# A change to a kernel

A Trainium2 kernel in Tile for eight cores. Each change is traced through the code before it is run; then its result is given, and at the end why.

## The inputs

From the reference program:

~~~python
kernel_name = 'mk_decoder_postln_d1_seqx_r8_706d42'
~~~

The reference program's inputs, by name, type and shape, before any split over the cores:

~~~text
x: bfloat16 [4, 256, 256]
ctx_1024: bfloat16 [4, 256, 128]
L0_attn_Wq: bfloat16 [2048, 256]
L0_attn_Wk: bfloat16 [1024, 256]
L0_attn_Wv: bfloat16 [1024, 256]
L0_attn_Wo: bfloat16 [256, 2048]
L0_attn_q_norm_w: bfloat16 [128]
L0_attn_k_norm_w: bfloat16 [128]
L0_xattn_in_proj_w: bfloat16 [256, 128]
L0_xattn_conv_w: bfloat16 [256, 1, 4]
L0_xattn_conv_b: bfloat16 [256]
L0_xattn_x_proj_w: bfloat16 [40, 256]
L0_xattn_dt_proj_w: bfloat16 [256, 8]
L0_xattn_dt_proj_b: bfloat16 [256]
L0_xattn_A_log: bfloat16 [256, 16]
L0_xattn_D: bfloat16 [256]
L0_ffn_c_fc: bfloat16 [256, 1024]
L0_ffn_c_proj: bfloat16 [256, 1024]
~~~

## The kernel

This version passes the check below. Parts that the changes do not touch are left out, as marked.

~~~python
import contextlib
from concourse import bass, mybir
from concourse.masks import make_identity
A = mybir.ActivationFunctionType
O = mybir.AluOpType
AX = mybir.AxisListType
E = mybir.EngineType
BF = mybir.dt.bfloat16
F32 = mybir.dt.float32
ALL = ("core_a", "core_b", "hbm")
MAGIC = 12582912.0
NEG = -1.0e30
def input_shard_spec():
    return {
        "ctx_1024": (("core_a", "core_b"), None, None),
        "L0_attn_Wq": (ALL, None),
        "L0_attn_Wk": (ALL, None),
        "L0_attn_Wv": (ALL, None),
        "L0_attn_Wo": (None, ALL),
        "L0_xattn_dt_proj_w": ("hbm", None),
        "L0_xattn_dt_proj_b": ("hbm",),
# ... lines 22 to 33 stand in the diff
            if k in self.last_w:
                deps.add(self.last_w[k])
        for k in w:
            if k in self.last_w:
                deps.add(self.last_w[k])
            deps.update(self.readers.get(k, ()))
        deps.discard(i)
        for k in r:
            self.readers.setdefault(k, []).append(i)
        for k in w:
            self.last_w[k] = i
            self.readers[k] = []
# ... lines 46 to 65 stand in the diff
        for k, us in self.users.items():
# ... lines 67 to 99 stand in the diff
                f.remove(min(f))
            for k in of.get(i, ()):
                rel[k] = max(rel.get(k, 0.0), fin[i])
                left[k] -= 1
                if not left[k]:
                    free[k.tag].append(rel[k])
            for j in succ[i]:
                pend[j] -= 1
# ... lines 108 to 115 stand in the diff
    def __call__(self):
        if self.tile is None:
            self.tile = self.make()
        return self.tile
def kernel(tc, ins, outs):
    nc = tc.nc
    V, S, P, T, Y = nc.vector, nc.scalar, nc.gpsimd, nc.tensor, nc.sync
    out = outs[0]
    groups = [list(range(8))]
    plan = Plan({"mm": 2, "tp": 2, "S": 2, "av": 2})
    op = plan.op
    with tc.sbuf_pool(name="c", bufs=1) as cp, tc.psum_pool(name="ps", bufs=2) as pp, contextlib.ExitStack() as stack:
        def ct(shape, dt, name):
            return cp.tile(shape, dt, name=name)
        cnt = [0]
        def psum(tag, shape=(128, 512), dt=F32):
            cnt[0] += 1
            nm = f"{tag}{cnt[0]}"
            return Ps(tag, lambda: pp.tile(list(shape), dt, name=nm, tag=tag))
        def mm():
            return psum("mm")
        def tp():
            return psum("tp", (128, 1024), BF)
        def sp():
            return psum("S")
        def avp():
            return psum("av")
        PC = 0.55
        def pe(cols, fn, r, w, **k):
            op("PE", cols, fn, r, w, **k)
        ident = ct([128, 128], BF, "ident")
        negm = ct([128, 128], BF, "negm")
        ones_b = ct([128, 512], BF, "ones_b")
        ones_f = ct([128, 128], F32, "ones_f")
# ... lines 150 to 153 left out
        xt = ct([128, 8, 256], BF, "xt")
        x_rows = ins["x"].rearrange("b s d -> (b s) d")
        x_flat = x_rows.rearrange("(t p) d -> p t d", p=128)
        wk = ct([128, 256], BF, "wk")
        wv = ct([128, 256], BF, "wv")
        wq = ct([128, 2, 256], BF, "wq")
        wo = ct([128, 2, 256], BF, "wo")
        cx = ct([128, 2, 128], BF, "cx")
        wi = ct([128, 2, 128], BF, "wi")
        cw = ct([128, 2, 4], BF, "cw")
# ... lines 164 to 169 left out
        fc = ct([128, 2, 1024], BF, "fc")
        fp = ct([128, 2, 1024], BF, "fp")
# ... lines 172 to 181 left out
        load(S, "wq", wq[:], ins["L0_attn_Wq"].rearrange("(t p) d -> p t d", p=128), 5000)
        load(Y, "xt1", xt[:, 4:8, :], x_flat[:, 4:8, :], 5500)
        load(S, "wv", wv[:], ins["L0_attn_Wv"][:, :], 5500)
        S.preload_act_table_set("natural_log_exp_and_others")
        load(P, "cbr", cbr[:], ins["L0_xattn_conv_b"].rearrange("(o p) -> o p", o=1), 4500)
        load(P, "xpw", xpw[:], ins["L0_xattn_x_proj_w"][:, :], 5000)
        load(P, "dtw", dtw[:, 0:8], ins["L0_xattn_dt_proj_w"][:, :], 5500)
        load(P, "dtw8", dtw[:, 8:9], ins["L0_xattn_dt_proj_b"].rearrange("(p o) -> p o", o=1), 6000)
# ... lines 190 to 193 left out
        load(Y, "wo", wo[:], ins["L0_attn_Wo"].rearrange("(t p) d -> p t d", p=128), 8000)
        P.memset(negm[:], 0.0)
        P.affine_select(
# ... lines 197 to 199 left out
        pidp = P.partition_id()
        load(P, "xo", xo[:], x_rows[bass.ds(pidp * 128, 128), :], 9000)
        load(P, "fc", fc[:], ins["L0_ffn_c_fc"].rearrange("(t p) h -> p t h", p=128), 12000)
        load(P, "fp", fp[:], ins["L0_ffn_c_proj"].rearrange("(t p) h -> p t h", p=128), 13000)
        V.memset(ones_f[:], 1.0)
# ... lines 205 to 207 left out
        V.memset(dtl[:], 1.0)
        xih = ct([128, 2, 259], BF, "xih")
        xil = ct([128, 2, 259], BF, "xil")
        V.memset(xih[:, :, 0:3], 0.0)
        V.memset(xil[:, :, 0:3], 0.0)
# ... lines 213 to 225 stand in the diff
                yield cc
        p0 = tp()
        def f():
            for t in range(2):
                T.transpose(p0()[:, t * 128:(t + 1) * 128], cx[:, t, :], ident[:])
        pe(140, f, ("cx",), (p0,))
        def f():
            for t in range(2):
# ... lines 234 to 246 stand in the diff
                T.matmul(xps()[:, t * 256:(t + 1) * 256], cwT[:, 256 + t * 128:256 + (t + 1) * 128], cwT[:, 0:256],
                         start=True, stop=True)
        pe(280, f, ("cwT",), (xps,))
        op("A", 478, lambda: S.copy(xih[:, :, 3:259], xps()[:].rearrange("p (t l) -> p t l", t=2)), (xps,), ("xih",))
        op("V", 602, lambda: V.tensor_tensor(xil[:, :, 3:259], xps()[:].rearrange("p (t l) -> p t l", t=2),
                                             xih[:, :, 3:259], O.subtract), (xps, "xih"), ("xil",))
# ... lines 253 to 256 left out
        def conv(t, i, w):
            o = vps()[:, t * 256:(t + 1) * 256]
            if i == 0:
                T.matmul(o, cbr[0:1, t * 128:(t + 1) * 128], ones_b[0:1, 0:256], start=True, stop=False)
            for k in range(4):
                T.matmul(o, dg[:, t, k, :], w[:, t, k:k + 256], start=False, stop=(k == 3 and i == 1))
        for t in range(2):
            pe(700, lambda t=t: conv(t, 0, xih), (f"dg{t}", "xih", "cbr"), (vps,))
            pe(560, lambda t=t: conv(t, 1, xil), (f"dg{t}", "xil"), (vps,))
        va = ct([128, 512], F32, "va")
        vb = ct([128, 512], F32, "vb")
        op("V", 598, lambda: V.tensor_scalar(va[:], vps()[:], -40.0, None, op0=O.max), (vps,), ("va",))
        op("A", 520, lambda: S.activation(va[:], va[:], A.Exp, scale=-1.0), ("va",), ("va",))
        op("A", 520, lambda: S.activation(vb[:], va[:], A.Ln, bias=1.0), ("va",), ("vb",))
        op("A", 520, lambda: S.activation(va[:], vb[:], A.Exp, scale=-1.0), ("vb",), ("va",))
        op("V", 602, lambda: V.tensor_tensor(u[:].rearrange("p t l -> p (t l)"), vps()[:], va[:], O.mult),
           (vps, "va"), ("u",))
        op("V", 335, lambda: V.tensor_copy(uh[:], u[:]), ("u",), ("uh",))
        op("P", 1105, lambda: P.tensor_tensor(ul[:], u[:], uh[:], O.subtract), ("u", "uh"), ("ul",))
        uo = ct([128, 256], F32, "uo")
        op("V", 202, lambda: V.tensor_copy(uo[:], u[:, bass.ds(hv, 1), :].rearrange("p o l -> p (o l)")),
# ... lines 278 to 286 left out
        op("V", 106, lambda: V.tensor_copy(xpT[:].rearrange("p t e -> p (t e)"), p1()[:, 0:80]), (p1,), ("xpT",))
        op("V", 198, lambda: V.tensor_copy(dtT[:], p1()[0:9, 128:256]), (p1,), ("dtT",))
        xp_ps = sp()
        for w_, nm in ((uh, "uh"), (ul, "ul")):
# ... lines 291 to 296 left out
        op("V", 331, lambda: V.tensor_copy(bc[:], xp_ps()[0:32, 0:256]), (xp_ps,), ("bc",))
# ... lines 298 to 302 left out
        op("V", 331, lambda: V.tensor_copy(dtl[0:8, :], dl_ps()[0:8, 0:256]), (dl_ps,), ("dtl",))
        bcd = nc.dram_tensor("bcd", [32, 256], BF)
        BC = ct([128, 32, 256], BF, "BC")
        op("Y", 600, lambda: Y.dma_start(out=bcd[:, :], in_=bc[:]), ("bc",), ("bcd",), lat=2000)
        for i in range(4):
            for o, nm in ((0, "B"), (16, "C")):
                def f(i=i, o=o):
                    Y.dma_start(
                        out=BC[:, o + i * 4:o + (i + 1) * 4, :].rearrange("p n l -> p (n l)"),
                        in_=bcd[o + i * 4:o + (i + 1) * 4, :].rearrange("n l -> (n l)").unsqueeze(0).to_broadcast([128, 1024]))
                op("Y", 900, f, ("bcd",), (f"{nm}{i}",), lat=2200)
        dbf = ct([128, 1], F32, "dbf")
        op("P", 125, lambda: P.tensor_copy(dbf[:], db[:]), ("db",), ("dbf",))
        dps = sp()
        pe(600, lambda: T.matmul(dps()[:, 0:256], dtT[:], dtl[:], start=True, stop=True), ("dtT", "dtl"), (dps,))
# ... lines 318 to 323 left out
        dtu = ct([128, 256], BF, "dtu")
        op("A", 264, lambda: S.activation(sa[:], dps()[:, 0:256], A.Abs), (dps,), ("sa",))
        op("A", 307, lambda: S.activation(sb[:], sa[:], A.Exp, scale=-1.0), ("sa",), ("sb",))
        op("A", 307, lambda: S.activation(sc[:], sb[:], A.Ln, bias=1.0), ("sb",), ("sc",))
        op("V", 202, lambda: V.tensor_scalar(s1[:], sb[:], 1.0 / 3.0, -0.5, op0=O.mult, op1=O.add), ("sb",), ("s1",))
        op("V", 202, lambda: V.tensor_scalar(sm[:], sb[:], 2.0 ** -8, None, op0=O.is_lt), ("sb",), ("sm",))
        op("V", 335, lambda: V.tensor_tensor(s1[:], s1[:], sb[:], O.mult), ("sb", "s1"), ("s1",))
        op("V", 335, lambda: V.scalar_tensor_tensor(s1[:], s1[:], 1.0, sb[:], op0=O.add, op1=O.mult), ("sb", "s1"), ("s1",))
        op("V", 335, lambda: V.copy_predicated(sc[:], sm[:], s1[:]), ("sm", "s1", "sc"), ("sc",))
        op("V", 396, lambda: V.scalar_tensor_tensor(dt[:], dps()[:, 0:256], 0.0, sc[:], op0=O.max, op1=O.add),
           (dps, "sc"), ("dt",))
        op("V", 335, lambda: V.tensor_tensor(dtu[:], dt[:], uo[:], O.mult), ("dt", "uo"), ("dtu",))
        Af = ct([128, 16], F32, "Af")
        op("A", 107, lambda: S.activation(Af[:], al[:], A.Exp), ("al",), ("Af0",))
        op("V", 77, lambda: V.tensor_scalar(Af[:], Af[:], -1.0, None, op0=O.mult), ("Af0",), ("Af",))
        wkT = ct([128, 2, 128], BF, "wkT")
        wvT = ct([128, 2, 128], BF, "wvT")
# ... lines 341 to 368 stand in the diff
        op("P", 150, lambda: P.tensor_scalar(wkq[:], qkf[:, 0:1], qkf[:, 1:2], 128.0 ** -0.5, op0=O.mult, op1=O.mult),
           ("qkf",), ("wkq",))
        kT = ct([128, 1024], BF, "kT")
        qT = ct([128, 2, 1024], BF, "qT")
        rq = ct([128, 8, 2], F32, "rq")
        for g in range(2):
            sl = slice(g * 512, (g + 1) * 512)
            ps = mm()
            def f(ps=ps, sl=sl):
                for k in range(2):
                    T.matmul(ps()[:], wkT[:, k, :], xT[:, k, sl], start=(k == 0), stop=(k == 1))
            pe(560, f, ("wkT", f"xT{g}0", f"xT{g}1"), (ps,))
            kr = ct([128, 512], BF, f"kr{g}")
# ... lines 382 to 398 stand in the diff
                def f(ps=ps, h=h, sl=sl):
# ... lines 400 to 410 stand in the diff
                    for h in range(2):
                        T.matmul(sq()[:, t * 2 + h:t * 2 + h + 1], qsqs[h][:, t * 128:(t + 1) * 128], ones_b[:, 0:1],
                                 start=True, stop=True)
            pe(500, f, (f"qsq{g}0", f"qsq{g}1"), (sq,))
            ql = ct([128, 8], F32, f"ql{g}")
            op("A", 151, lambda sq=sq, ql=ql: S.activation(ql[:], sq()[:, 0:8], A.Ln, scale=1.0 / 128, bias=eps6[:]),
               (sq,), (f"ql{g}",))
            op("A", 100, lambda ql=ql, g=g: S.activation(rq[:, g * 4:(g + 1) * 4, :].rearrange("p t h -> p (t h)"), ql[:],
                                                          A.Exp, scale=-0.5), (f"ql{g}",), (f"rq{g}",))
            ps = mm()
            def f(ps=ps, g=g):
                for t in range(4):
                    for k in range(2):
                        T.matmul(ps()[:, t * 128:(t + 1) * 128], xT[:, k, g * 512 + t * 128:g * 512 + (t + 1) * 128],
# ... lines 425 to 438 stand in the diff
            g = b // 2
            for qt in range(2):
                t = b * 2 + qt
                s_ps = sp()
                def f(s_ps=s_ps, qt=qt, t=t, b=b):
                    sv = s_ps()[:].rearrange("p (h k) -> p h k", h=2)
                    for h in range(2):
                        T.matmul(sv[:, h, :], qT[:, h, t * 128:(t + 1) * 128], kT[:, b * 256:(b + 1) * 256],
                                 start=True, stop=(qt == 0))
                        if qt == 1:
                            T.matmul(sv[:, h, 128:256], ident[:], negm[:], start=False, stop=True)
                pe(280 + qt * 140, f, (f"qT{g}0", f"qT{g}1", f"kT{g}"), (s_ps,))
# ... lines 451 to 454 left out
                op("V", 598, lambda s_ps=s_ps, mx=mx: V.reduce_max(mx[:], s_ps()[:].rearrange("p (h k) -> p h k", h=2),
                                                                  axis=AX.X), (s_ps,), (f"mx{t}",))
                op("V", 71, lambda mx=mx, nb=nb, t=t: V.scalar_tensor_tensor(nb[:], mx[:], -1.0, rq[:, t, :], op0=O.mult,
                                                                             op1=O.mult),
                   (f"mx{t}", f"rq{g}"), (f"nb{t}",))
                for h in range(2):
                    op("A", 451, lambda s_ps=s_ps, h=h, t=t, pr=pr, nb=nb: S.activation(
                        pr[:, h, :], s_ps()[:, h * 256:(h + 1) * 256], A.Exp, bias=nb[:, h:h + 1],
                        scale=rq[:, t, h:h + 1]), (s_ps, f"nb{t}"), (f"pr{m}{h}",))
                PT = ring["PT"][m]
                pt = tp()
                for h in range(2):
                    def f(h=h, pr=pr, pt=pt):
                        for j in range(2):
                            o = j * 256 + h * 128
# ... lines 470 to 476 stand in the diff
                        for j in range(2):
                            T.matmul(av()[:, h * 129:(h + 1) * 129], PT[:, j, h, :], vt[:, b * 2 + j, :],
                                     start=(j == 0), stop=(j == 1))
                pe(300, f, (f"PT{m}", f"vt{g}"), (av,))
                ri = ct([128, 2], F32, f"ri{t}")
                an = ring["an"][m]
                op("V", 77, lambda av=av, ri=ri: V.reciprocal(
                    ri[:], av()[:, 0:258].rearrange("p (h e) -> p h e", h=2)[:, :, 128:129].rearrange("p h o -> p (h o)")),
                    (av,), (f"ri{t}",))
                op("V", 335, lambda av=av, ri=ri, an=an: V.tensor_tensor(
                    an[:], av()[:, 0:258].rearrange("p (h e) -> p h e", h=2)[:, :, 0:128],
                    ri[:].unsqueeze(2).to_broadcast([128, 2, 128]), O.mult), (av, f"ri{t}"), (f"an{m}",))
                at = psum("mm", (128, 1024), BF)
                ao = ring["ao"][m]
                def f(an=an, at=at):
                    for h in range(2):
# ... lines 493 to 505 stand in the diff
        def f():
            c = cc1["c"]
# ... lines 508 to 514 stand in the diff
        op("P", 300, f, ("cc1", "rbuf"), ("cc2",))
        hs = ct([128, 16, 256], BF, "hs")
        dBu = ct([128, 16, 256], BF, "dBu")
        hC = ct([128, 16, 256], BF, "hC")
        for i in range(8):
            n0 = i * 2
            for n in range(n0, n0 + 2):
# ... lines 522 to 533 stand in the diff
                dBu[:, n0:n0 + 2, :].rearrange("p n l -> p (n l)"), 0.0, O.mult, O.add),
                (f"dA{n0}", f"dA{n0 + 1}", f"dBu{n0}", f"dBu{n0 + 1}"), (f"hs{i}",))
            op("P", 1107, lambda n0=n0: P.tensor_tensor(hC[:, n0:n0 + 2, :], hs[:, n0:n0 + 2, :],
                                                        BC[:, 16 + n0:16 + n0 + 2, :], O.mult),
               (f"hs{i}", f"C{i // 2}"), (f"hC{i}",))
        yp = mm()
        for i in range(8):
            def f(i=i):
                for n in range(i * 2, i * 2 + 2):
                    T.matmul(yp()[:, 0:256], ident[:], hC[:, n, :], start=(n == 0), stop=(n == 15))
            pe(280, f, (f"hC{i}", "cc1"), (yp,))
        ysb = ct([128, 256], F32, "ysb")
        op("V", 396, lambda: V.scalar_tensor_tensor(ysb[:], uo[:], dbf[:], yp()[:, 0:256], op0=O.mult, op1=O.add),
           (yp, "uo", "dbf"), ("ysb",))
        def ln_stats(src, r, name):
# ... lines 549 to 553 left out
            op("V", 70, lambda: V.bn_aggr(mv[:], st[:]), (name + "st",), (name + "mv",))
            op("A", 188, lambda: S.activation(lt[:], mv[:, 1:2], A.Ln, bias=eps5[:]), (name + "mv",), (name + "lt",))
            op("A", 94, lambda: S.activation(rs[:], lt[:], A.Exp, scale=-0.5), (name + "lt",), (name + "rs",))
            return mv, rs
        xr = sp()
# ... lines 559 to 565 stand in the diff
        x1 = ct([128, 256], F32, "x1")
        ge = ct([128, 256], F32, "ge")
        gl = ct([128, 256], F32, "gl")
        gs = ct([128, 256], F32, "gs")
        x1b = ct([128, 256], BF, "x1b")
        xy = ct([128, 256], F32, "xy")
        gg = ct([128, 4, 256], BF, "gg")
        op("V", 70, lambda: V.tensor_scalar(nr[:, 0:1], rs1[:], -1.0, None, op0=O.mult), ("l1rs",), ("nr0",))
        op("V", 70, lambda: V.tensor_tensor(nr[:, 1:2], mv1[:, 0:1], rs1[:], O.mult), ("l1rs", "l1mv"), ("nr1",))
        op("A", 451, lambda: S.activation(ge[:], xr()[:, 0:256], A.Exp, scale=nr[:, 0:1], bias=nr[:, 1:2]),
           (xr, "nr0", "nr1"), ("ge",))
        op("V", 452, lambda: V.tensor_scalar(x1[:], xr()[:, 0:256], mv1[:, 0:1], rs1[:], op0=O.subtract, op1=O.mult),
           (xr, "l1rs", "l1mv"), ("x1",))
        op("A", 307, lambda: S.activation(gl[:], ge[:], A.Ln, bias=1.0), ("ge",), ("gl",))
        op("A", 307, lambda: S.activation(gs[:], gl[:], A.Exp, scale=-1.0), ("gl",), ("gs",))
        op("V", 335, lambda: V.tensor_tensor(xy[:], x1[:], ysb[:], O.mult), ("x1", "ysb"), ("xy",))
        op("V", 335, lambda: V.tensor_tensor(gg[:, 0, :], xy[:], gs[:], O.mult), ("xy", "gs"), ("gg0",))
        op("V", 469, lambda: V.tensor_copy(gg[:, 1:4, :], gg[:, 0:1, :].to_broadcast([128, 3, 256])), ("gg0",), ("gg",))
        op("V", 202, lambda: V.tensor_copy(x1b[:], x1[:]), ("x1",), ("x1b",), bias=-3000)
# ... lines 585 to 590 left out
        op("P", 600, f, ("cc2", "gg"), ("grecv", "cc2"), lat=2800)
        def f():
            cc3["m"] = coll(ev[:])
            cc3["c"] = cc3["m"].__enter__()
        op("P", 300, f, ("cc2", "grecv"), ("cc3",))
        gp = ct([128, 2, 128], BF, "gp")
        op("V", 202, lambda: V.tensor_copy(
# ... lines 598 to 619 stand in the diff
            V.tensor_scalar(th[:, 2:4], scl[:], -0.5, None, op0=O.mult)
            V.tensor_tensor(s1v[:, 0:1], scl[:, 0:1], scl[:, 0:1], O.mult)
            V.tensor_scalar(s1v[:, 1:2], scl[:, 0:1], 255.0 ** 0.5, None, op0=O.mult)
            V.tensor_scalar(s2d[:], scl[:, 1:2], 1.0 / 255.0, None, op0=O.mult)
        op("V", 350, f, ("scl",), ("th",))
        tab = [[ct([128, 1024], BF, f"t{c}{k}") for c in "ab"] for k in range(2)]
        q1 = ct([128, 2, 1024], BF, "q1")
        q2T = ct([128, 8, 256], BF, "q2T")
        for i, (w_, nm) in enumerate(((fc, "fc"), (fp, "fp"))):
            for k in range(2):
                ta, tb = tab[k]
                op("V", 396, lambda ta=ta, w_=w_, k=k, i=i: V.tensor_scalar(ta[:], w_[:, k, :], th[:, i:i + 1], None, op0=O.is_gt),
                   ("th", nm), (f"ta{k}",))
                op("V", 396, lambda tb=tb, w_=w_, k=k, i=i: V.tensor_scalar(tb[:], w_[:, k, :], th[:, 2 + i:3 + i], -1.0,
                                                                           op0=O.is_lt, op1=O.mult),
# ... lines 635 to 641 stand in the diff
                        def f(ps=ps, ta=ta, tb=tb, g=g):
                            for c in range(4):
                                o = (g * 4 + c) * 128
                                T.matmul(ps()[:, c * 128:(c + 1) * 128], ta[:, o:o + 128], ident[:], start=True, stop=False)
                                T.matmul(ps()[:, c * 128:(c + 1) * 128], tb[:, o:o + 128], ident[:], start=False, stop=True)
# ... lines 647 to 653 stand in the diff
            for r in range(2):
                T.matmul(x2p()[:, r * 128:(r + 1) * 128], gp[:, r, :], ident[:], start=False, stop=(r == 1))
        pe(140, f, ("gp",), (x2p,))
        mv2, rs2 = ln_stats(lambda: x2p()[:, 0:256], (x2p,), "l2")
        x2 = ct([128, 256], BF, "x2")
# ... lines 659 to 665 stand in the diff
            ps = mm()
            sl = slice(i * 512, (i + 1) * 512)
            def f(ps=ps, sl=sl):
                for k in range(2):
                    T.matmul(ps()[:], x2T[:, k, :], q1[:, k, sl], start=(k == 0), stop=(k == 1))
            pe(560, f, ("x2T", "q10", "q11"), (ps,))
            op("V", 598, lambda ps=ps, i=i: V.reduce_max(hm[:, i:i + 1], ps()[:], axis=AX.X), (ps,), (f"hm{i}",))
            op("A", 571, lambda ps=ps, sl=sl: S.activation(tr_[:, sl], ps()[:], A.Relu, scale=s1v[:, 1:2]), (ps, "th"), (f"tr{i}",))
            op("A", 520, lambda sl=sl: S.activation(tr_[:, sl], tr_[:, sl], A.Square), (f"tr{i}",), (f"tr{i}",))
# ... lines 675 to 679 left out
        def f():
            V.tensor_scalar(m1[:], hm[:, 0:1], hm[:, 1:2], 0.0, op0=O.max, op1=O.max)
            V.scalar_tensor_tensor(m2[:], m1[:], s1v[:, 0:1], m1[:], op0=O.mult, op1=O.mult)
# ... lines 683 to 685 left out
        hq = ct([128, 1024], BF, "hq")
        hqT = ct([128, 8, 128], BF, "hqT")
        ops_ = avp()
        for i in range(2):
            sl = slice(i * 512, (i + 1) * 512)
            vv = ct([128, 512], F32, f"vv{i}")
            op("V", 396, lambda vv=vv, sl=sl: V.tensor_scalar(vv[:], tr_[:, sl], rx[:], MAGIC, op0=O.mult, op1=O.add),
               (f"tr{i}", "rx"), (f"vv{i}",))
# ... lines 694 to 700 stand in the diff
                             start=(i == 0 and c == 0), stop=(i == 1 and c == 3))
            pe(560, f, (f"hqT{i}", "q2T00", "q2T01", "q2T10", "q2T11"), (ops_,))
        op("V", 70, lambda: V.tensor_tensor(so[:], xm[:], s2d[:], O.mult), ("rx", "th"), ("so",))
        x3p = ct([128, 256], F32, "x3p")
        op("V", 396, lambda: V.scalar_tensor_tensor(x3p[:], ops_()[:, 0:256], so[:], x2[:], op0=O.mult, op1=O.add),
           (ops_, "so", "x2"), ("x3p",))
        mv3, rs3 = ln_stats(lambda: x3p[:], ("x3p",), "l3")
        x3 = ct([128, 256], BF, "x3")
        op("V", 300, lambda: V.tensor_scalar(x3[:], x3p[:], mv3[:, 0:1], rs3[:], op0=O.subtract, op1=O.mult),
# ... lines 710 to 715 left out
        op("P", 600, f, ("cc3", "x3"), ("ev", "cc3"), lat=3300)
        seq = plan.order()
        with tc.manual_schedule(engines={E.PE, E.DVE, E.Activation, E.Pool, E.SP}):
            pe_t = 0.0
            for start, eng, cost, fn in seq:
                if fn is None:
# ... lines 722 to 728 stand in the diff
            Y.dma_start(out=of[:, 0:4, :], in_=ev[:, 0:4, :])
            S.dma_start(out=of[:, 4:8, :], in_=ev[:, 4:8, :])
~~~

## The check

Each version is built for the chip and then run in the instruction-level simulator with its race detector on. The run must end, and the outputs must be finite and agree with the reference within bounds. A version can fail by a data race, a semaphore race, a deadlock, NaN or inf, wrong values, a read of memory that it has not written, or a refusal by the build. The simulator fills memory that was never written with NaN and refuses most reads of bytes that still belong to an earlier tile. Tile gives a tile its slot at its first write; tiles of one tag take their slots in the order in which the code first writes them, while other ready work may be reordered; a deadlock over slots is found when the kernel is built. The race detector takes semaphore waits and drains, with what follows from them, as order. Queue order serves between TensorE's matmuls and transposes, except in the row-tile case below; on another engine it does not order a compute instruction's write after an earlier compute instruction's read, whatever the distance. It also counts as data races, when nothing orders them, two engines on one PSUM bank and 32-partition quadrant, reads included; two matmuls from different row tiles of one tiling mode into one bank and quadrant; and two Pool instructions in which different Q7 cores both read or both write the same 16 partitions, the cores being counted from each operand's start partition. A wait on an engine's compute instruction covers its earlier compute instructions. Most reads of SBUF or PSUM bytes last written under another tensor's name are refused, padding included.

## Change 1, to the kernel above

~~~diff
--- before.py
+++ after.py
@@ -22,12 +22,41 @@
         "L0_xattn_A_log": ("hbm", None),
         "L0_xattn_D": ("hbm",),
     }
+HINTS = [
+    -46450, -18140, -43480, -9930, -11000, 8590, 15960, 11330, 5720, -7150, -34010, -22860, -7820, -28660, -57020, -27190,
+    -36770, -56330, -32710, -60320, -67930, -30150, -45600, -23050, -6330, 3860, -8350, -15640, -10650, -21110, 3650, 22520,
+    640, 34450, 680, 21090, 26430, 46460, -8070, 20440, 14490, 7150, 6340, 52950, 27270, 35450, 35650, 39350,
+    45920, 63480, 24770, 28420, 35270, 21320, 10020, 26090, 20450, 33930, 32940, 22790, 28080, 31690, 68560, 38590,
+    52570, 28430, 52800, 70820, 79520, 8060, 58740, 11380, 20480, 20780, 36700, 2730, 19220, 16060, -13300, 9320,
+    -3980, 13880, 19040, 12200, 23140, 8750, 8070, 14130, 36900, 54630, 31440, 28660, 37480, 56730, 51350, 29670,
+    50760, 31400, 48440, 21490, 52570, 41600, 40990, 66410, 44550, 49800, 35510, 46690, 2220, 6610, 2360, -6900,
+    -2670, -3310, 21750, -5050, 2810, -23410, -8960, -310, -13810, -19300, -4900, -6030, -4650, -7700, -15470, 22230,
+    -2260, -10000, -19070, 1700, 8790, -13290, -10450, 13460, -5310, 34310, -31360, 2260, -14510, -4690, 4950, -19990,
+    -8950, -31840, -15950, 28860, 50320, 14800, 33230, 360, 28410, 32010, 26320, 40770, 22550, 52330, 44100, 3460,
+    33730, 16930, 19540, 19020, 2360, 16710, 47410, 28750, 9660, 58610, 28500, -19960, 30390, 18660, 46190, 33680,
+    31370, 2060, 7310, 33480, 11420, -160, 2170, -17810, 27840, -3460, -14830, 1060, -25440, 1120, -17970, -45100,
+    12450, 7730, 15140, 60810, 31560, 67120, 62550, 34530, 22770, 20300, 16020, 27120, 2740, -4450, 30350, -8210,
+    11210, 13360, 16370, 3860, 31030, 25510, 31620, 10720, 16810, 6280, 8080, 9060, 10990, -1330, -5730, -1310,
+    -7380, 11000, 17540, 12540, -9040, -13770, -30120, 5700, 890, 9170, 10820, -9400, -14640, -6530, 20260, 2130,
+    21030, 13980, -17670, -10100, -16500, -28150, -7660, -3520, -19950, 28670, 18440, 36600, -37910, -39840, -17270, -28440,
+    -10920, 2370, -10100, -10710, -24090, -21640, -6190, 12540, -16270, -16710, -17180, -38680, -16410, 1210, -35150, -40740,
+    -48820, -33310, -21680, -47140, -46120, -26130, -26270, -49530, -19250, -21690, 19020, -18200, -1310, -44980, -23190, -45630,
+    -58100, -32600, -29020, -45810, -49200, -56200, -39090, -36750, -49430, -46750, -43670, -8430, -29350, -23880, -26030, -34810,
+    -31650, -34800, -27640, -43090, -4280, -42690, -48010, -31930, -15150, -51520, -39770, -8620, -42060, -5500, -28240, -8570,
+    -11550, -33140, 2210, -33810, -56640, -67060, 10480, -1350, 12380, -2950, 21000, 11320, -4370, -1650, 12780, -3950,
+    18190, 22180, -16660, -26160, -14370, -11680, 33370, -2220, 21590, 32360, 48230, 31620, -19860, -4490, -1000, -19810,
+    -56660, -72710, -51100, -35290, -45290, -15360, -33710, -29850, -54490, -35340, -48680, -80150, -61480, -39920, -71420, -39670,
+    2560, -8810, -11640, -17980, 8030, -21940, 14780, 21770, -1160, -15940, -21100, -28550, -10350, 4940, -3960, 4720,
+    -18250, 17340, 13170, -4480, -47390, -33560, -42150, -31730, -36300, -18780, -43470, 3450, 10500, -9740, 6550, 2590,
+    6840, -22000, -9340,
+]
 class Plan:
     CROSS, SAME = 140.0, 60.0
     def __init__(self, bufs):
         self.ops, self.last_w, self.readers, self.bufs = [], {}, {}, bufs
         self.users = {}
-    def op(self, eng, cost, fn, r=(), w=(), lat=0.0, bias=0.0):
+        self.bias = 0.0
+    def op(self, eng, cost, fn, r=(), w=(), lat=0.0, bias=0.0, alt=()):
         i = len(self.ops)
         deps = set()
         for k in r:
@@ -46,20 +75,20 @@
         for k in (*r, *w):
             if isinstance(k, Ps):
                 self.users.setdefault(k, []).append(i)
-        self.ops.append([eng, cost, fn, deps, lat, bias])
+        self.ops.append([((eng, cost, fn), *alt), deps, lat, bias + self.bias])
         return i
     def order(self):
         ops, n = self.ops, len(self.ops)
         succ = [[] for _ in range(n)]
         for i, o in enumerate(ops):
-            for d in o[3]:
+            for d in o[1]:
                 succ[d].append(i)
         pri = [0.0] * n
         for i in reversed(range(n)):
-            o = ops[i]
-            tail = max((pri[j] + (self.CROSS if ops[j][0] != o[0] else self.SAME) for j in succ[i]), default=0.0)
-            pri[i] = tail + o[1] + o[4]
-        pri = [p + o[5] for p, o in zip(pri, ops)]
+            eng, cost, _ = ops[i][0][0]
+            tail = max((pri[j] + (self.CROSS if ops[j][0][0][0] != eng else self.SAME) for j in succ[i]), default=0.0)
+            pri[i] = tail + cost + ops[i][2]
+        pri = [p + o[3] + h for p, o, h in zip(pri, ops, HINTS, strict=True)]
         first = {us[0]: k for k, us in self.users.items()}
         left = {k: len(us) for k, us in self.users.items()}
         of = {}
@@ -67,33 +96,34 @@
             for i in us:
                 of.setdefault(i, set()).add(k)
         free = {t: [0.0] * b for t, b in self.bufs.items()}
-        eng_t, fin, start = {}, {}, {}
-        rel = {}
-        pend = [len(o[3]) for o in ops]
+        eng_t, fin, start, on, rel = {}, {}, {}, {}, {}
+        pend = [len(o[1]) for o in ops]
         ready = {i for i in range(n) if not pend[i]}
         while ready:
             best = {}
             for i in ready:
-                eng, cost, _, deps, _, _ = ops[i]
                 if i in first and not free[first[i].tag]:
                     continue
-                s = eng_t.get(eng, 0.0)
-                for d in deps:
-                    s = max(s, fin[d] + (self.CROSS if ops[d][0] != eng else self.SAME))
-                if i in first:
-                    s = max(s, min(free[first[i].tag]) + self.CROSS)
-                best.setdefault(eng, []).append((s, i))
+                cand = []
+                for a in ops[i][0]:
+                    t = eng_t.get(a[0], 0.0)
+                    for d in ops[i][1]:
+                        t = max(t, fin[d] + (self.CROSS if on[d][0] != a[0] else self.SAME))
+                    if i in first:
+                        t = max(t, min(free[first[i].tag]) + self.CROSS)
+                    cand.append((t + a[1], t, a))
+                _, t, a = min(cand, key=lambda c: c[0])
+                best.setdefault(a[0], []).append((t, i, a))
             assert best, "no step can start"
             pick = None
-            for eng, c in best.items():
-                s0 = min(c)[0]
-                s, i = min(((s, i) for s, i in c if s <= s0 + 40.0), key=lambda x: (-pri[x[1]], x[1]))
-                if pick is None or s < pick[0]:
-                    pick = (s, i)
-            s, i = pick
-            eng, cost, _, _, lat, _ = ops[i]
-            start[i], fin[i] = s, s + cost + lat
-            eng_t[eng] = s + cost
+            for c in best.values():
+                t0 = min(x[0] for x in c)
+                x = min((x for x in c if x[0] <= t0 + 40.0), key=lambda x: (-pri[x[1]], x[1]))
+                if pick is None or x[0] < pick[0]:
+                    pick = x
+            t, i, a = pick
+            start[i], fin[i], on[i] = t, t + a[1] + ops[i][2], a
+            eng_t[a[0]] = t + a[1]
             ready.discard(i)
             if i in first:
                 f = free[first[i].tag]
@@ -108,8 +138,8 @@
                 if not pend[j]:
                     ready.add(j)
         assert len(start) == n
-        seq = sorted(range(n), key=lambda i: (start[i], i))
-        return [(start[i], ops[i][0], ops[i][1], ops[i][2]) for i in seq]
+        self.live = [(k.tag, start[us[0]], rel[k]) for k, us in self.users.items()]
+        return [(start[i], *on[i]) for i in sorted(range(n), key=lambda i: (start[i], i))]
 class Ps:
     def __init__(self, tag, make):
         self.tag, self.make, self.tile = tag, make, None
@@ -213,13 +243,17 @@
         vt = ct([128, 8, 129], BF, "vt")
         V.memset(vt[:, :, 128:129], 1.0)
         dA = ct([128, 16, 256], F32, "dA")
+        pida = S.partition_id()
         pidv = V.partition_id()
         hv = V.snap(pidv % 2)
         bv = V.snap(pidv // 2)
-        warm = psum("av")
-        def dummy(n):
-            for _ in range(n):
-                T.matmul(warm()[:], ones_b[:, 0:128], ones_b[:], start=True, stop=True)
+        def dummy(t0, t1):
+            for tag, bufs in plan.bufs.items():
+                if sum(a < t1 + 300 and b > t0 - 600 for g, a, b in plan.live if g == tag) < bufs:
+                    w = psum(tag)
+                    for _ in range(min(16, int((t1 - t0) * 0.65 / 260))):
+                        T.matmul(w()[:], ones_b[:, 0:128], ones_b[:], start=True, stop=True)
+                    return
         @contextlib.contextmanager
         def coll(shared):
             with tc.collective(replica_groups=groups, shared_outs=[shared], sems=1) as cc:
@@ -234,13 +268,17 @@
                 T.transpose(p0()[:, 256 + t * 128:256 + (t + 1) * 128], wi[:, t, :], ident[:])
         pe(140, f, ("wi",), (p0,))
         cwT = ct([128, 512], BF, "cwT")
-        op("V", 331, lambda: V.tensor_copy(cwT[:], p0()[:, 0:512]), (p0,), ("cwT",))
+        op("V", 331, lambda: V.tensor_copy(cwT[:], p0()[:, 0:512]), (p0,), ("cwT",),
+           alt=(("A", 478, lambda: S.copy(cwT[:], p0()[:, 0:512])),))
         dg = ct([128, 2, 4, 128], BF, "dg")
         for t in range(2):
             def f(t=t):
                 V.tensor_tensor(dg[:, t], ident[:].unsqueeze(1).to_broadcast([128, 4, 128]),
                                 cw[:, t, :].unsqueeze(2).to_broadcast([128, 4, 128]), O.mult)
-            op("V", 602, f, ("cw",), (f"dg{t}",))
+            def fP(t=t):
+                P.tensor_tensor(dg[:, t], ident[:].unsqueeze(1).to_broadcast([128, 4, 128]),
+                                cw[:, t, :].unsqueeze(2).to_broadcast([128, 4, 128]), O.mult)
+            op("V", 602, f, ("cw",), (f"dg{t}",), alt=(("P", 1107, fP),))
         xps = sp()
         def f():
             for t in range(2):
@@ -341,28 +379,26 @@
         wqT = ct([128, 2, 256], BF, "wqT")
         woT = ct([128, 2, 256], BF, "woT")
         xT = ct([128, 2, 1024], BF, "xT")
-        def tr(srcs, dst, key, keys, eng):
+        def tr(srcs, dst, key, keys):
             p = tp()
             n = len(srcs)
             def f():
                 for i, s in enumerate(srcs):
                     T.transpose(p()[:, i * 128:(i + 1) * 128], s, ident[:])
             pe(70 * n, f, keys, (p,))
-            if eng == "V":
-                op("V", 66 + 66.5 * n, lambda: V.tensor_copy(dst, p()[:, 0:n * 128]), (p,), (key,))
-            else:
-                op("A", 50 + 107 * n, lambda: S.copy(dst, p()[:, 0:n * 128]), (p,), (key,))
-        tr([wk[:, k * 128:(k + 1) * 128] for k in range(2)], wkT[:].rearrange("p k d -> p (k d)"), "wkT", ("wk",), "A")
+            op("V", 66 + 66.5 * n, lambda: V.tensor_copy(dst, p()[:, 0:n * 128]), (p,), (key,),
+               alt=(("A", 50 + 107 * n, lambda: S.copy(dst, p()[:, 0:n * 128])),))
+        tr([wk[:, k * 128:(k + 1) * 128] for k in range(2)], wkT[:].rearrange("p k d -> p (k d)"), "wkT", ("wk",))
         for g in range(2):
             for k in range(2):
                 tr([xt[:, g * 4 + t, k * 128:(k + 1) * 128] for t in range(4)], xT[:, k, g * 512:(g + 1) * 512],
-                   f"xT{g}{k}", (f"xt{g}",), "A" if k else "V")
+                   f"xT{g}{k}", (f"xt{g}",))
             if g == 0:
                 tr([wq[:, t, k * 128:(k + 1) * 128] for k in range(2) for t in range(2)],
-                   wqT[:].rearrange("p k d -> p (k d)"), "wqT", ("wq",), "V")
-                tr([wv[:, k * 128:(k + 1) * 128] for k in range(2)], wvT[:].rearrange("p k d -> p (k d)"), "wvT", ("wv",), "A")
+                   wqT[:].rearrange("p k d -> p (k d)"), "wqT", ("wq",))
+                tr([wv[:, k * 128:(k + 1) * 128] for k in range(2)], wvT[:].rearrange("p k d -> p (k d)"), "wvT", ("wv",))
         tr([wo[:, t, k * 128:(k + 1) * 128] for k in range(2) for t in range(2)],
-           woT[:].rearrange("p k d -> p (k d)"), "woT", ("wo",), "V")
+           woT[:].rearrange("p k d -> p (k d)"), "woT", ("wo",))
         qkf = ct([128, 2], F32, "qkf")
         wkq = ct([128, 1], F32, "wkq")
         op("P", 125, lambda: P.tensor_copy(qkf[:], qk[:]), ("qn", "kn"), ("qkf",))
@@ -382,17 +418,22 @@
             ksq = ct([128, 512], BF, f"ksq{g}")
             kl = ct([128, 512], F32, f"kl{g}")
             kx = ct([128, 512], BF, f"kx{g}")
-            op("A", 478, lambda ps=ps, kr=kr: S.copy(kr[:], ps()[:]), (ps,), (f"kr{g}",))
-            op("V", 335, lambda kr=kr, ksq=ksq: V.tensor_tensor(ksq[:], kr[:], kr[:], O.mult), (f"kr{g}",), (f"ksq{g}",))
+            op("A", 478, lambda ps=ps, kr=kr: S.copy(kr[:], ps()[:]), (ps,), (f"kr{g}",),
+               alt=(("V", 602, lambda ps=ps, kr=kr: V.tensor_copy(kr[:], ps()[:])),))
+            op("V", 335, lambda kr=kr, ksq=ksq: V.tensor_tensor(ksq[:], kr[:], kr[:], O.mult), (f"kr{g}",), (f"ksq{g}",),
+               alt=(("P", 1107, lambda kr=kr, ksq=ksq: P.tensor_tensor(ksq[:], kr[:], kr[:], O.mult)),))
+            krw = ct([128, 512], BF, f"krw{g}")
+            op("P", 1700, lambda kr=kr, krw=krw: P.tensor_scalar(krw[:], kr[:], wkq[:], None, op0=O.mult),
+               (f"kr{g}", "wkq"), (f"krw{g}",), alt=(("V", 230, lambda kr=kr, krw=krw: V.tensor_scalar(
+                   krw[:], kr[:], wkq[:], None, op0=O.mult)),))
             p2 = mm()
             pe(280, lambda p2=p2, ksq=ksq: T.matmul(p2()[:], ones_b[:, 0:128], ksq[:], start=True, stop=True),
                (f"ksq{g}",), (p2,))
             op("A", 571, lambda p2=p2, kl=kl: S.activation(kl[:], p2()[:], A.Ln, scale=1.0 / 128, bias=eps6[:]),
                (p2,), (f"kl{g}",))
             op("A", 520, lambda kl=kl, kx=kx: S.activation(kx[:], kl[:], A.Exp, scale=-0.5), (f"kl{g}",), (f"kx{g}",))
-            op("V", 663, lambda kr=kr, kx=kx, sl=sl: V.scalar_tensor_tensor(kT[:, sl], kr[:], wkq[:], kx[:], op0=O.mult,
-                                                                         op1=O.mult),
-               (f"kr{g}", f"kx{g}", "wkq"), (f"kT{g}",))
+            op("V", 335, lambda krw=krw, kx=kx, sl=sl: V.tensor_tensor(kT[:, sl], krw[:], kx[:], O.mult),
+               (f"krw{g}", f"kx{g}"), (f"kT{g}",))
             qsqs = []
             for h in range(2):
                 ps = mm()
@@ -400,11 +441,13 @@
                     for k in range(2):
                         T.matmul(ps()[:], wqT[:, k, h * 128:(h + 1) * 128], xT[:, k, sl], start=(k == 0), stop=(k == 1))
                 pe(560, f, ("wqT", f"xT{g}0", f"xT{g}1"), (ps,))
-                op("A", 478, lambda ps=ps, h=h, sl=sl: S.copy(qT[:, h, sl], ps()[:]), (ps,), (f"qT{g}{h}",))
+                op("A", 478, lambda ps=ps, h=h, sl=sl: S.copy(qT[:, h, sl], ps()[:]), (ps,), (f"qT{g}{h}",),
+                   alt=(("V", 602, lambda ps=ps, h=h, sl=sl: V.tensor_copy(qT[:, h, sl], ps()[:])),))
                 qsq = ct([128, 512], BF, f"qsq{g}{h}")
                 qsqs.append(qsq)
                 op("P", 1107, lambda qsq=qsq, h=h, sl=sl: P.tensor_tensor(qsq[:], qT[:, h, sl], qT[:, h, sl], O.mult),
-                   (f"qT{g}{h}",), (f"qsq{g}{h}",))
+                   (f"qT{g}{h}",), (f"qsq{g}{h}",),
+                   alt=(("V", 335, lambda qsq=qsq, h=h, sl=sl: V.tensor_tensor(qsq[:], qT[:, h, sl], qT[:, h, sl], O.mult)),))
             sq = avp()
             def f(sq=sq, qsqs=qsqs):
                 for t in range(4):
@@ -425,14 +468,25 @@
                                  wvT[:, k, :], start=(k == 0), stop=(k == 1))
             pe(600, f, ("wvT", f"xT{g}0", f"xT{g}1"), (ps,))
             op("A", 478, lambda ps=ps, g=g: S.copy(vt[:, g * 4:(g + 1) * 4, 0:128], ps()[:].rearrange("p (t d) -> p t d", t=4)),
-               (ps,), (f"vt{g}",))
-        rbuf = ct([128, 8, 256], BF, "rbuf")
+               (ps,), (f"vt{g}",),
+               alt=(("V", 602, lambda ps=ps, g=g: V.tensor_copy(vt[:, g * 4:(g + 1) * 4, 0:128], ps()[:].rearrange(
+                   "p (t d) -> p t d", t=4))),))
+        rbuf = ct([128, 8, 260], BF, "rbuf")
         cc1 = {}
         def f():
             cc1["m"] = coll(rbuf[:])
             cc1["c"] = cc1["m"].__enter__()
         op("P", 300, f, ("ul",), ("cc1",))
-        abuf = ct([128, 8, 256], BF, "abuf")
+        abuf = ct([128, 8, 260], BF, "abuf")
+        fab = ct([128, 2], F32, "fab")
+        junk = ct([128, 2, 128], BF, "junk")
+        for i, (w_, nm) in enumerate(((fc, "fc"), (fp, "fp"))):
+            op("A", 450, lambda w_=w_, i=i: S.activation(
+                junk[:], w_[:, :, bass.ds(pida * 128, 128)], A.Abs, accum_out=fab[:, i:i + 1]), (nm,), (f"fab{i}",))
+        op("V", 90, lambda: V.tensor_copy(abuf[:, :, 256:258], fab[:].unsqueeze(1).to_broadcast([128, 8, 2])),
+           ("fab0", "fab1"), ("abh",))
+        op("V", 90, lambda: V.tensor_tensor(abuf[:, :, 258:260], fab[:].unsqueeze(1).to_broadcast([128, 8, 2]),
+                                            abuf[:, :, 256:258], O.subtract), ("fab0", "fab1", "abh"), ("abl",))
         ring = {nm: [ct(shape, BF, f"{nm}{i}") for i in range(3)] for nm, shape in (
             ("pr", [128, 2, 256]), ("PT", [128, 2, 2, 128]), ("an", [128, 2, 128]), ("ao", [128, 2, 128]))}
         for b in range(4):
@@ -470,7 +524,8 @@
                             T.transpose(pt()[:, o:o + 128], pr[:, h, j * 128:(j + 1) * 128], ident[:])
                     pe(140, f, (f"pr{m}{h}",), (pt,))
                 op("V", 331, lambda PT=PT, pt=pt: V.tensor_copy(PT[:].rearrange("p j h q -> p (j h q)"), pt()[:, 0:512]),
-                   (pt,), (f"PT{m}",))
+                   (pt,), (f"PT{m}",),
+                   alt=(("A", 478, lambda PT=PT, pt=pt: S.copy(PT[:].rearrange("p j h q -> p (j h q)"), pt()[:, 0:512])),))
                 av = avp()
                 def f(av=av, PT=PT, b=b):
                     for h in range(2):
@@ -493,13 +548,15 @@
                         T.transpose(at()[:, h * 128:(h + 1) * 128], an[:, h, :], ident[:])
                 pe(140, f, (f"an{m}",), (at,))
                 op("A", 264, lambda ao=ao, at=at: S.copy(ao[:].rearrange("p h q -> p (h q)"), at()[:, 0:256]),
-                   (at,), (f"ao{m}",))
+                   (at,), (f"ao{m}",),
+                   alt=(("V", 198, lambda ao=ao, at=at: V.tensor_copy(ao[:].rearrange("p h q -> p (h q)"), at()[:, 0:256])),))
                 ps = mm()
                 def f(ps=ps, ao=ao):
                     for h in range(2):
                         T.matmul(ps()[:, 0:256], ao[:, h, :], woT[:, h, :], start=(h == 0), stop=(h == 1))
                 pe(280, f, (f"ao{m}", "woT"), (ps,))
-                op("A", 264, lambda ps=ps, t=t: S.copy(abuf[:, t, :], ps()[:, 0:256]), (ps,), (f"ab{t}",))
+                op("A", 264, lambda ps=ps, t=t: S.copy(abuf[:, t, 0:256], ps()[:, 0:256]), (ps,), (f"ab{t}",),
+                   alt=(("V", 331, lambda ps=ps, t=t: V.tensor_copy(abuf[:, t, 0:256], ps()[:, 0:256])),))
         grecv = ct([128, 8, 128], BF, "grecv")
         ev = ct([128, 8, 256], BF, "ev")
         cc2, cc3 = {}, {}
@@ -508,7 +565,7 @@
             inc = c.remote_dma_broadcast_einops(rbuf[:], abuf[:], remote_sem=c.sems[0], rearrange="R p S f -> S p R f")
             c.wait_inc(c.sems[0], inc, acquire=[rbuf[:]])
             cc1["m"].__exit__(None, None, None)
-        op("P", 600, f, ("cc1", *[f"ab{t}" for t in range(8)]), ("rbuf", "cc1"), lat=3300)
+        op("P", 600, f, ("cc1", "abh", "abl", *[f"ab{t}" for t in range(8)]), ("rbuf", "cc1"), lat=3300)
         def f():
             cc2["m"] = coll(grecv[:])
             cc2["c"] = cc2["m"].__enter__()
@@ -522,12 +579,9 @@
                 op("A", 400, lambda n=n: S.activation(dA[:, n, :], dt[:], A.Exp, scale=Af[:, n:n + 1]),
                    ("dt", "Af"), (f"dA{n}",))
                 op("P", 60, lambda n=n: P.memset(dA[:, n, 0:1], 0.0), (), (f"dA{n}",))
-                if n % 4 != 0:
-                    op("V", 202, lambda n=n: V.tensor_tensor(dBu[:, n, :], BC[:, n, :], dtu[:], O.mult),
-                       (f"B{n // 4}", "dtu"), (f"dBu{n}",))
-                else:
-                    op("P", 625, lambda n=n: P.tensor_tensor(dBu[:, n, :], BC[:, n, :], dtu[:], O.mult),
-                       (f"B{n // 4}", "dtu"), (f"dBu{n}",))
+                op("V", 202, lambda n=n: V.tensor_tensor(dBu[:, n, :], BC[:, n, :], dtu[:], O.mult),
+                   (f"B{n // 4}", "dtu"), (f"dBu{n}",),
+                   alt=(("P", 625, lambda n=n: P.tensor_tensor(dBu[:, n, :], BC[:, n, :], dtu[:], O.mult)),))
             op("V", 1116, lambda n0=n0: V.tensor_tensor_scan(
                 hs[:, n0:n0 + 2, :].rearrange("p n l -> p (n l)"),
                 dA[:, n0:n0 + 2, :].rearrange("p n l -> p (n l)"),
@@ -559,7 +613,7 @@
         def f():
             T.matmul(xr()[:, 0:256], ident[:], xo[:], start=True, stop=False)
             for r in range(8):
-                T.matmul(xr()[:, 0:256], ident[:], rbuf[:, r, :], start=False, stop=(r == 7))
+                T.matmul(xr()[:, 0:256], ident[:], rbuf[:, r, 0:256], start=False, stop=(r == 7))
         pe(1260, f, ("rbuf", "xo"), (xr,))
         mv1, rs1 = ln_stats(lambda: xr()[:, 0:256], (xr,), "l1")
         nr = ct([128, 2], F32, "nr")
@@ -598,22 +652,15 @@
             gp[:].rearrange("p r f -> p (r f)"),
             grecv[:].rearrange("p (b r) f -> p b (r f)", r=2)[:, bass.ds(bv, 1), :].rearrange("p o f -> p (o f)")),
             ("grecv",), ("gp",))
-        fab = ct([128, 8], F32, "fab")
-        junk = ct([128, 512], BF, "junk")
-        for i, (w_, nm) in enumerate(((fc, "fc"), (fp, "fp"))):
-            for k in range(4):
-                op("A", 613, lambda w_=w_, i=i, k=k: S.activation(
-                    junk[:], w_[:, k // 2, (k % 2) * 512:(k % 2) * 512 + 512], A.Abs,
-                    accum_out=fab[:, i * 4 + k:i * 4 + k + 1]), (nm,), (f"fab{i}{k}",))
         fs = avp()
-        pe(60, lambda: T.matmul(fs()[:, 0:8], ones_f[:], fab[:], start=True, stop=True),
-           tuple(f"fab{i}{k}" for i in range(2) for k in range(4)), (fs,))
+        pe(60, lambda: T.matmul(fs()[:, 0:32], ones_b[:, 0:128], rbuf[:, :, 256:260], start=True, stop=True),
+           ("rbuf",), (fs,))
         sps_r = ct([128, 2], F32, "sps_r")
         scl = ct([128, 2], F32, "scl")
         th = ct([128, 4], F32, "th")
         s1v = ct([128, 2], F32, "s1v")
         s2d = ct([128, 1], F32, "s2d")
-        op("V", 70, lambda: V.reduce_sum(sps_r[:], fs()[:, 0:8].rearrange("p (i k) -> p i k", i=2), axis=AX.X), (fs,), ("sps_r",))
+        op("V", 70, lambda: V.reduce_sum(sps_r[:], fs()[:, 0:32].rearrange("p (k i) -> p i k", i=2), axis=AX.X), (fs,), ("sps_r",))
         op("V", 70, lambda: V.tensor_scalar(scl[:], sps_r[:], 1.0 / 262144, 1e-5, op0=O.mult, op1=O.max), ("sps_r",), ("scl",))
         def f():
             V.tensor_scalar(th[:, 0:2], scl[:], 0.5, None, op0=O.mult)
@@ -635,7 +682,8 @@
                    ("th", nm), (f"tb{k}",))
                 if i == 0:
                     op("V", 602, lambda k=k, ta=ta, tb=tb: V.tensor_tensor(q1[:, k, :], ta[:], tb[:], O.add),
-                       (f"ta{k}", f"tb{k}"), (f"q1{k}",))
+                       (f"ta{k}", f"tb{k}"), (f"q1{k}",),
+                       alt=(("P", 2200, lambda k=k, ta=ta, tb=tb: P.tensor_tensor(q1[:, k, :], ta[:], tb[:], O.add)),))
                 else:
                     for g in range(2):
                         ps = mm()
@@ -647,7 +695,9 @@
                         pe(560, f, (f"ta{k}", f"tb{k}"), (ps,))
                         op("A", 478, lambda ps=ps, g=g, k=k: S.copy(q2T[:, g * 4:(g + 1) * 4, k * 128:(k + 1) * 128],
                                                                     ps()[:].rearrange("p (c d) -> p c d", c=4)),
-                           (ps,), (f"q2T{g}{k}",))
+                           (ps,), (f"q2T{g}{k}",),
+                           alt=(("V", 602, lambda ps=ps, g=g, k=k: V.tensor_copy(
+                               q2T[:, g * 4:(g + 1) * 4, k * 128:(k + 1) * 128], ps()[:].rearrange("p (c d) -> p c d", c=4))),))
         x2p = sp()
         pe(140, lambda: T.matmul(x2p()[:, 0:256], ident[:], x1b[:], start=True, stop=False), ("x1b",), (x2p,))
         def f():
@@ -659,7 +709,7 @@
         op("V", 452, lambda: V.tensor_scalar(x2[:], x2p()[:, 0:256], mv2[:, 0:1], rs2[:], op0=O.subtract, op1=O.mult),
            (x2p, "l2mv", "l2rs"), ("x2",))
         x2T = ct([128, 2, 128], BF, "x2T")
-        tr([x2[:, k * 128:(k + 1) * 128] for k in range(2)], x2T[:].rearrange("p k t -> p (k t)"), "x2T", ("x2",), "V")
+        tr([x2[:, k * 128:(k + 1) * 128] for k in range(2)], x2T[:].rearrange("p k t -> p (k t)"), "x2T", ("x2",))
         hm = ct([128, 2], F32, "hm")
         tr_ = ct([128, 1024], F32, "tr")
         for i in range(2):
@@ -694,7 +744,7 @@
             op("V", 335, lambda vv=vv, sl=sl: V.tensor_scalar(hq[:, sl], vv[:], MAGIC, None, op0=O.subtract),
                (f"vv{i}",), (f"hq{i}",))
             tr([hq[:, i * 512 + c * 128:i * 512 + (c + 1) * 128] for c in range(4)],
-               hqT[:, i * 4:(i + 1) * 4, :].rearrange("p c t -> p (c t)"), f"hqT{i}", (f"hq{i}",), "V")
+               hqT[:, i * 4:(i + 1) * 4, :].rearrange("p c t -> p (c t)"), f"hqT{i}", (f"hq{i}",))
             def f(i=i):
                 for c in range(4):
                     T.matmul(ops_()[:, 0:256], hqT[:, i * 4 + c, :], q2T[:, i * 4 + c, :],
@@ -722,7 +772,7 @@
                     continue
                 if eng == "PE":
                     if start - pe_t > 600:
-                        dummy(min(14, int((start - pe_t) * 0.6 / 260)))
+                        dummy(pe_t, start)
                     pe_t = start + cost
                 fn()
             of = out.rearrange("b s d -> (b s) d").rearrange("(t p) d -> p t d", p=128)
~~~

### Trace

1. Hunks in order.
 - `HINTS`: a list of 25 rows of 16 plus 3, 403 numbers, added to the priorities. `op` gains `alt`; `ops` entries become `[alternatives, deps, lat, bias]`.
 - `order()`: picks an engine per step, keeps `on[i]`, and records `self.live`.
 - `pida = S.partition_id()`; `warm` goes, and `dummy(t0, t1)` makes a fresh PSUM tile in tag mm, tp, S or av.
 - Alternatives for `cwT`, `dg`, `tr`, `kr`, `ksq`, `krw`, `qT`, `qsq`, `vt`, `PT`, `ao`, `abuf`, `dBu`, `q1`, `q2T`; `tr` loses its `eng` argument.
 - New `krw{g}` [128,512] BF; `kT` becomes `krw * kx`.
 - `rbuf` and `abuf` widen from 256 to 260 columns; `fab` is now [128,2], `junk` [128,2,128]; columns 256:260 carry partial sums through the first broadcast.
 - `xr` reads `rbuf[:, r, 0:256]`; `fs` multiplies `ones_b` by `rbuf[:, :, 256:260]`; `sps_r` sums 32 columns.

2. Plan bookkeeping. Does any index still use the old layout? Dependencies are `o[1]`, latency `ops[i][2]`, bias `o[3]`, alternatives `ops[i][0]`, each tuple `(eng, cost, fn)`. The return gives `(start[i], *on[i])`, four values, and the last loop unpacks `start, eng, cost, fn`. `zip(..., strict=True)` needs exactly 403 steps. Some `op` calls are in left-out lines, so that count cannot be completed here, and no printed line contradicts it.

3. Can the new priorities break data order? A step enters `ready` only when `pend` is 0, and its time is at least `fin[d] + 60`, so it sorts after its producers whichever engine was chosen. Keys carry write-after-read through `readers`. Groups in one bank need care: `conv` for t=1 starts with `start=True`, which clears that bank's bits over all its columns; the Trainium skill's PSUM page says the zero region is the whole 2 KiB bank. The four `vps` steps all write key `vps`, so they run (0,xih), (0,xil), (1,xih), (1,xil), and no half-finished group is cleared. `yp`, `x2p` and `ops_` are chained by their keys in the same way.

4. `dummy` and slots. Could a new tile wait for a slot held by a tile whose last user is issued later?
 - The code counts tiles of a tag with `a < t1 + 300 and b > t0 - 600` and proceeds only when that is below `bufs`, which is 2.
 - At emission, a tile already written has `a <= t1`. If any of its users is still to be emitted, its `b` exceeds `t1`, so it is counted. At most one slot is then held by unfinished code.
 - The other slot's users were all emitted earlier and depend only on earlier code.
 - Example: t0=10000, t1=11300 gives int(1300*0.65/260)=3 matmuls into one `w`. The smallest gap above 600 gives 1, and the cap is 16.
 - `w` has no reader and is released after its last matmul; a later dummy in that tag follows on the same PE queue.
 - If every tag is full, nothing is emitted.
 - `plan.live` is set by `plan.order()` before the loop, and `rel[k]` exists for each `Ps` with users.
 The slot cycle does not arise.

5. Dummy banks. Four tags of two 2 KiB tiles make 8 banks, the whole of PSUM, and the fresh tiles take slots of those tags rather than new banks. Two live tiles never share a bank, so a dummy's `start=True` cannot clear an open group's bits, nor meet a V or A read in that bank: Tile holds the slot until the earlier tile's accessors are done.

6. Alternatives by engine. GpSimd may not touch PSUM. The P forms are `dg` (from `ident`, `cw`), `ksq` (`kr`), `dBu` (`BC`, `dtu`) and `q1` (`ta`, `tb`), plus the primary `krw` and the existing `qsq`: all SBUF. Every alternative that reads a PSUM tile (`cwT`, `tr`, `kr`, `qT`, `vt`, `PT`, `ao`, `abuf`, `q2T`) is on A or V and writes SBUF. P operands start at partition 0 and span 128, so the Q7 cores keep the same partitions from one instruction to the next. Loop variables are bound as defaults; in `tr`, `p`, `dst` and `n` belong to each call.

7. Ring buffers with a changing engine. `PT[m]` may be written by A in one trip and by V three trips later. Key `PT{m}` keeps emission behind the earlier `av` matmuls, and Tile adds the waits from the accesses. Likewise `ta`/`tb` for i=1 wait on the `q1` readers of i=0.

8. `krw`. It is written from `kr{g}` and `wkq`, both keyed; its scalar is a [128,1] F32 operand. `kT` then reads `krw` and `kx`, both BF. One extra bf16 rounding of K, relative 2^-9 at most, is of the size of the roundings already in `kr` and `kx`.

9. `fab`. `w_[:, :, bass.ds(pida * 128, 128)]` on core 7 covers 896:1024 of 1024, in bounds, and its shape [128,2,128] matches `junk`. `pida` lives on the scalar engine, which executes the activation. The accumulator adds along the free dimension, so `fab[p,i]` is the sum over both t blocks and 128 columns. Eight cores cover 1024 columns once, if every core holds the same `fc`; the old code summed the full local tensor with divisor 262144, which agrees with 256*1024. `junk` is overwritten by two steps on A only, and nobody reads it.

10. Who fills columns 256:260? `abh` writes 256:258 for all 8 destinations with bf16(`fab`); `abl` writes 258:260 with `fab` minus that. The broadcast waits on `abh`, `abl` and `ab0`..`ab7`, which write 0:256 of each row. Every byte of `abuf` is therefore written before it is sent. With "R p S f -> S p R f", destination S receives `abuf[:, S, :]` from each sender at `rbuf[:, R, :]`; since the sums were copied to every S, each core gets all 8 senders' sums. Both APs have the same [128,8,260] shape.

11. The sum. `rbuf[:, :, 256:260]` is 8*4=32 moving columns into `fs()[:, 0:32]`. Is a 3-D moving operand against a flat output refused? The element counts agree and the partition step is in dim 0; the Trainium skill does not say more about shape matching, so a small doubt remains. Column r*4+j holds hi0, hi1, lo0, lo1. "(k i)" with i=2 makes i the parity: i=0 takes columns 0, 2, 4, ..., 30, the hi and lo of `fc`; i=1 takes those of `fp`. Sixteen terms each, the right grouping. High plus low bf16 keeps about 16 bits, and accumulation is in fp32, so the scale moves by roughly 1e-5 relative.

12. Order at `rbuf`. Both `xr` and `fs` name key "rbuf", written by the Pool step containing `c.wait_inc(..., acquire=[rbuf[:]])`. They are emitted after it, and Tile orders PE after that acquire. No semaphore is added; the same `inc` from the call is waited on. `cc1`, `cc2`, `cc3` keep their chain, and the schedule is the same program on every core, so the collectives enter in one order.

13. Weighing. The riskiest new access is the read of `rbuf[:, :, 256:260]`, closed by `op("P", 600, f, ("cc1", "abh", "abl", ...` and the acquire. The slot risk in `dummy` is closed by the `< bufs` count. What remains is the unseen length of the op list and the shape rule of the matmul. The forecast is a pass.

Verdict before the run: it passes the check (chance of passing: 83 in 100).

### Result

The version passed the check.

## Why change 1 passed

A near version deadlocked:

~~~text
concourse.bass_interp.DeadlockException: Deadlock detected!
Tile av56_769 (needed by I-770, InstMatmult from kernel.py::529) is waiting for a slot of tag 'av' of pool 'ps' (bufs=2); all of that tag's slots are held by av1_313, av66_749.
If the tiles on a line above must be live at the same time, raise bufs= for their tag or give some of them another tag.
Core 0, ins I-771, InstMatmult from kernel.py::529 deadlocked waiting for instruction I-770, InstMatmult from kernel.py::529 to start in instruction I-771
Core 0, ins I-772, InstMatmult from kernel.py::529 deadlocked waiting for instruction I-771, InstMatmult from kernel.py::529 to start in instruction I-772
[cut]
~~~

From that version to this one:

~~~diff
--- before.py
+++ after.py
@@ -139,4 +139,5 @@
                     ready.add(j)
         assert len(start) == n
+        self.live = [(k.tag, start[us[0]], rel[k]) for k, us in self.users.items()]
         return [(start[i], *on[i]) for i in sorted(range(n), key=lambda i: (start[i], i))]
 class Ps:
@@ -247,8 +248,11 @@
         hv = V.snap(pidv % 2)
         bv = V.snap(pidv // 2)
-        warm = psum("av")
-        def dummy(n):
-            for _ in range(n):
-                T.matmul(warm()[:], ones_b[:, 0:128], ones_b[:], start=True, stop=True)
+        def dummy(t0, t1):
+            for tag, bufs in plan.bufs.items():
+                if sum(a < t1 + 300 and b > t0 - 600 for g, a, b in plan.live if g == tag) < bufs:
+                    w = psum(tag)
+                    for _ in range(min(16, int((t1 - t0) * 0.65 / 260))):
+                        T.matmul(w()[:], ones_b[:, 0:128], ones_b[:], start=True, stop=True)
+                    return
         @contextlib.contextmanager
         def coll(shared):
@@ -769,5 +773,5 @@
                 if eng == "PE":
                     if start - pe_t > 600:
-                        dummy(min(14, int((start - pe_t) * 0.6 / 260)))
+                        dummy(pe_t, start)
                     pe_t = start + cost
                 fn()
~~~

The riskiest place is the filler tile that `dummy` writes outside the plan's slot count. `Plan` gives tag `av` two slots and knows nothing of filler.

In the near version `warm = psum("av")` is the first `psum` call, hence `av1`, and it stays live until its last filler matmul. `av56` and `av66` are likely attention `av` tiles two trips apart: each trip makes five PSUM tiles. The plan may keep both live. With `av1` that makes three for two slots, and the message says so: `av56_769` waits while `av1_313, av66_749` hold the tag. What would free them likely lies behind I-770.

Here `self.live` records each planned lifetime, and a fresh `w` is taken only where the count of overlapping lifetimes is `< bufs`. Steps are emitted by start, so a written tile with users still to come has a start at most `t1` and an end after it; it is counted. One slot is therefore free or depends only on emitted code, and `w` has no later user.

The rule, from the message and the code: tiles live together must not exceed a tag's `bufs`. The kernel before the change has the same `warm`; only its emission order, without `HINTS` and alternatives, can have protected it. That order is not printed. The deadlock arises in the build, so no program reaches a chip.

The trace in hindsight. The forecast was right. Step 4 decided it: it tests the filler against planned lifetimes and closes on the `< bufs` count, the very line the near version lacks. It did not set the old long-lived `warm` beside the plan, but its argument covers that case. One number is false: step 8 puts a bf16 rounding at 2^-9 relative at most, but bf16 keeps 8 significant bits, so rounding to nearest can be off by up to 2^-8. Its conclusion stands, since `kr` and `kx` are rounded to the same format. Recounted: 25*16+3 = 403 hints, 3 matmuls for a 1300 gap, 32 columns, 16 terms per sum. Step 2 rested on left-out `op` calls and step 11 on an unstated shape rule; the pass settles both, since `strict=True` raised nothing and the matmul built. Whether other hints would also pass was not run.

To carry over. When a schedule is reordered against a slot model, check that every tile of each tag is counted in that model for its whole life, or, like the filler here, is written in one burst in a slot the plan leaves free, with no later user. A filler tile written in one burst in a slot the plan leaves free, with no later user, closes no slot cycle.
